# A change to a kernel

A Trainium2 kernel in Tile. Each change is traced through the code before it is run; then its result is given, and at the end why.

## The kernel

This version passes the check below. Parts that the changes do not touch are left out, as marked.

~~~python
from contextlib import ExitStack
import concourse.bass as bass
import concourse.tile as tile
from concourse import mybir
from concourse.masks import make_identity
from concourse._compat import with_exitstack
F32 = mybir.dt.float32
I32 = mybir.dt.int32
AF = mybir.ActivationFunctionType
OP = mybir.AluOpType
AX = mybir.AxisListType
PSUM = bass.MemoryType.PSUM
DRAM = bass.MemoryType.DRAM
P = 128
# ... lines 15 to 22 left out
ET = mybir.EngineType
# ... lines 24 to 49 left out
):
    nc = tc.nc
    N, F = x.shape
    E = src.shape[0]
    NB = (N + P - 1) // P
    NFULL = N // P
    NREM = N - NFULL * P
    CE = 8
# ... lines 58 to 62 left out
    NG = NGF + 1
    GROUPS = [(g * GE, P, CE) for g in range(NGF)] + [(NGF * GE, TP, TCE)]
    RW = 2 * F + 1
    ROWS = 50 * P
# ... lines 67 to 70 left out
    dram = ctx.enter_context(tc.tile_pool(name="dram", bufs=1, space=DRAM))
    p_src = dram.tile([NB * P, F], F32, name="p_src")
    p_dst = dram.tile([NB * P, F], F32, name="p_dst")
# ... lines 74 to 77 left out
    const = ctx.enter_context(tc.tile_pool(name="const", bufs=1))
# ... lines 79 to 86 left out
    nc.vector.tensor_scalar(dump, part, float(N), None, op0=OP.add)
# ... lines 88 to 92 left out
    before = const.tile([P, P], F32, name="before")
    nc.vector.tensor_scalar(before, cols, part, None, op0=OP.is_lt)
# ... lines 95 to 133 left out
    keep = ctx.enter_context(tc.tile_pool(name="keep", bufs=1))
# ... lines 135 to 137 left out
    lof = keep.tile([P, NG, CE], F32, name="lof")
    hif = keep.tile([P, 2, NG, CE], F32, name="hif")
    ew3 = keep.tile([P, NG, CE], F32, name="ew3")
    with tc.tile_pool(name="init", bufs=1) as init, \
            tc.tile_pool(name="initw", bufs=3) as initw, \
            tc.tile_pool(name="initp", bufs=2, space=PSUM) as initp:
# ... lines 144 to 175 left out
        for b0 in range(0, NB, 4):
# ... lines 177 to 189 left out
    with tc.tile_pool(name="eload", bufs=2) as eload, \
            tc.tile_pool(name="egat", bufs=3) as egat, \
            tc.tile_pool(name="ework", bufs=2) as ework, \
            tc.tile_pool(name="eout", bufs=6) as eout, \
            tc.tile_pool(name="ep1", bufs=2, space=PSUM) as ep1, \
            tc.tile_pool(name="ep2", bufs=2, space=PSUM) as ep2, \
            tc.tile_pool(name="ep3", bufs=3, space=PSUM) as ep3:
# ... lines 197 to 220 left out
            earlier = ework.tile([P, 2, CE, P], F32, name="earlier", bufs=1)
# ... lines 222 to 226 left out
            to = ework.tile([P, 2, CE], F32, name="to")
# ... lines 228 to 303 left out
    with tc.tile_pool(name="nload", bufs=2) as nload, \
            tc.tile_pool(name="nwork", bufs=2) as nwork, \
            tc.tile_pool(name="np", bufs=1, space=PSUM) as npp:
        for b0 in range(0, NB, 4):
# ... lines 308 to 346 left out
            py = npp.tile([P, 4, F], F32, name="py")
# ... lines 348 to 354 left out
        for b0 in range(0, NB, CB):
            xb = x1[:, b0:b0 + CB]
            for other, to in ((xb, n2), (attw[:, 0:1].to_broadcast([P, CB, F]), a_t[:, 0]),
# ... lines 358 to 360 left out
                nc.vector.tensor_reduce(to[:, b0:b0 + CB], sq, AX.X, OP.add)
# ... lines 362 to 371 left out
        nc.vector.tensor_scalar(lp, lp, 0.5, None, op0=OP.mult)
# ... lines 373 to 375 left out
        nc.vector.tensor_scalar(se, y2, 1.0 / 7, 1.0 / 5, op0=OP.mult, op1=OP.add)
        nc.vector.tensor_mul(se, se, y2)
        nc.vector.tensor_scalar(se, se, 1.0 / 3, None, op0=OP.add)
        nc.vector.tensor_mul(se, se, y2)
        nc.vector.tensor_scalar(se, se, 1.0, None, op0=OP.add)
# ... lines 381 to 390 left out
    with tc.tile_pool(name="aload", bufs=2) as aload, \
            tc.tile_pool(name="awork", bufs=2) as awork, \
            tc.tile_pool(name="ap1", bufs=3, space=PSUM) as ap1, \
            tc.tile_pool(name="ap2", bufs=1, space=PSUM) as ap2:
        pS = ap2.tile([P, 2, NB], F32, name="pS")
        for g, (e0, n, C) in enumerate(GROUPS):
# ... lines 397 to 404 left out
            for s in range(2):
                nc.vector.tensor_tensor(
                    hot[:n, :C, 1 - s], cols[:n, None, :NB].to_broadcast([n, C, NB]),
                    hif[:n, s, g, :C, None].to_broadcast([n, C, NB]), op=OP.is_equal)
            lo = awork.tile([P, CE, P], F32, name="lo")
            nc.vector.tensor_tensor(
                lo[:n, :C], cols[:n, None, :].to_broadcast([n, C, P]),
                lof[:n, g, :C, None].to_broadcast([n, C, P]), op=OP.is_equal)
# ... lines 413 to 420 left out
            nc.vector.tensor_reduce(lg[:n, :C], pick[:n, :C].rearrange("p c s b -> p c (s b)"),
                                    AX.X, OP.add)
# ... lines 423 to 426 left out
            for c in range(C):
                nc.tensor.matmul(pS, lhsT=lo[:n, c], rhs=hot[:n, c, 1:3],
                                 start=(g == 0 and c == 0), stop=(g == NG - 1 and c == C - 1))
        nc.vector.tensor_copy(att_sum, pS)
    with tc.tile_pool(name="fload", bufs=3) as fload, tc.tile_pool(name="fwork", bufs=2) as fwork:
# ... lines 432 to 435 left out
        nc.vector.tensor_scalar(f1, att_sum[:, 1], 1.0, None, op0=OP.add)
        nc.vector.tensor_mul(f1, f1, s_log)
        n2 = stat.tile([P, NB], F32, name="n2b")
        for b0 in range(0, NB, CB):
# ... lines 440 to 442 left out
            for t, a in zip(t_src, (fa, fb)):
# ... lines 444 to 452 left out
            nc.vector.tensor_reduce(n2[:, sl], sq, AX.X, OP.add)
# ... lines 454 to 465 left out
        nc.vector.tensor_scalar(xn, xn, MAXNORM, None, op0=OP.mult)
        nc.vector.tensor_mul(fac, fac, xn)
        for b0 in range(0, NB, CB):
# ... lines 469 to 472 left out
        nc.sync.dma_start(out[:NFULL * P].rearrange("(b p) f -> p b f", p=P), x1[:, :NFULL])
        nc.sync.dma_start(out[NFULL * P:], x1[:NREM, NFULL])
W = 64
WE = 256
# ... lines 477 to 485 stand in the diff
    return (1, 2, 0)[g % 3] if g % 5 == 0 else None
FIRST = (896, 640)
GENS = ((0, 512, 304), (31, 512, 304), (62, 384, 192), (83, 256, 116))
# ... lines 489 to 514 left out
):
    nc = tc.nc
    with tc.tile_pool(name="verdict", bufs=1) as verdict:
        bad = verdict.tile([1, 1], I32, name="bad")
        window_path(tc, bad, x, src, dst, edge_attr, edge_weight, Wm1, bm1, Wm2, bm2, Wm3, bm3,
                    Wu1, bu1, Wu2, bu2, Wi1, bi1, Wi2, bi2, att_w, att_b, out)
        again = nc.values_load(bad[0:1, 0:1], min_val=0, max_val=1,
                               skip_runtime_bounds_check_because="it is the result of a comparison")
# ... lines 523 to 526 left out
def window_path(ctx, tc, bad, x, src, dst, edge_attr, edge_weight, Wm1, bm1, Wm2, bm2, Wm3, bm3,
# ... lines 528 to 531 left out
    N, F = x.shape
    E = src.shape[0]
    NB = (N + P - 1) // P
    NFULL = N // P
    NREM = N - NFULL * P
    ROWS = 50 * P
# ... lines 538 to 541 left out
    NG = (E + GE - 1) // GE
# ... lines 543 to 545 left out
    assert F == P and 0 < NREM < P and LAST % 2 == 0 and LAST < WE and WE - LAST <= E
    assert N + GE - TAIL + (NG * 4 - NWIN) * 0 > 0 and N + WE - LAST <= ROWS and NG <= P
    LP = LAST // 2
    def windows(g):
        return min(4, NWIN - 4 * g)
    dram = ctx.enter_context(tc.tile_pool(name="dram", bufs=1, space=DRAM))
    p_src = dram.tile([ROWS, F], F32, name="p_src")
# ... lines 553 to 563 stand in the diff
    const = ctx.enter_context(tc.tile_pool(name="const", bufs=1))
    ident = const.tile([P, P], F32, name="ident")
    make_identity(nc, ident)
    part = const.tile([P, 1], F32, name="part")
    nc.gpsimd.iota(part, pattern=[[0, 1]], base=0, channel_multiplier=1,
                   allow_small_or_imprecise_dtypes=True)
    caps = const.tile([P, len(GENS), 8], F32, name="caps")
    dumps = const.tile([P, len(GENS), 2, 8], F32, name="dumps")
    nc.vector.memset(caps[:, :, :3], float(FIRST[0]))
    for j, (_, cap, _) in enumerate(GENS):
        nc.vector.memset(caps[:, j, 3:], float(cap))
        for b0, n, c in ((0, 3, FIRST[0]), (3, 5, cap)):
            nc.gpsimd.iota(dumps[:, j, :, b0:b0 + n], pattern=[[n * P, 2], [P, n]], base=NB * c,
                           channel_multiplier=1, allow_small_or_imprecise_dtypes=True)
    cols = const.tile([P, P], F32, name="cols")
    nc.gpsimd.iota(cols, pattern=[[1, P]], base=0, channel_multiplier=0,
                   allow_small_or_imprecise_dtypes=True)
    cols_b = const.tile([P, P], BF16, name="cols_b")
    nc.vector.tensor_copy(cols_b, cols)
# ... lines 583 to 590 left out
    nc.vector.tensor_scalar(tri, cols, part, None, op0=OP.is_gt)
# ... lines 592 to 596 left out
    nc.vector.tensor_scalar(noff, part, -float(KR), -STEP, op0=OP.add, op1=OP.mult)
# ... lines 598 to 615 left out
    sent = until.enter_context(tc.tile_pool(name="sent", bufs=1, side="right"))
    NL = 12
    lws = [sent.tile([P, F], F32, name=f"lw{i}") for i in range(NL)]
    nc.vector.memset(lws[0], 0.0)
    later(lws[0][KR:KR + RADIAL], Wm1[2 * F:])
# ... lines 621 to 627 left out
    nc.vector.tensor_scalar(third, part.to_broadcast([P, P]), 3.0, None, op0=OP.is_lt)
# ... lines 629 to 660 left out
    keep = ctx.enter_context(tc.tile_pool(name="keep", bufs=1))
    src_i = sent.tile([P, 8, NG], I32, name="src_i")
    rel = sent.tile([P, 8, NG], F32, name="rel")
    hif = keep.tile([P, 2, 8, NG], F32, name="hif")
    lof = keep.tile([P, 8, NG], F32, name="lof")
# ... lines 666 to 672 stand in the diff
    nc.vector.memset(badc, 0.0)
    ZR = 4 * RW
    zrow = const.tile([P, ZR], F32, name="zrow")
    nc.vector.memset(zrow, 0.0)
    def fills(t, cap, lo):
        rows = t[:(NB - 1) * cap].rearrange("(h r) f -> h r f", r=cap)
        c = cap // P
        out_ = [(t[(NB - 1) * cap:NB * cap].rearrange("(p r) f -> p r f", p=P),
                 zrow[:, None, :RW].to_broadcast([P, c, RW]))]
        for r in range(lo, cap, 32):
            n = min(32, cap - r)
            out_.append((rows[:, r:r + n].rearrange("h (i r) f -> h i (r f)", r=4),
                         zrow[:NB - 1, None].to_broadcast([NB - 1, n // 4, ZR])))
        return out_
# ... lines 687 to 691 left out
    ROW5 = len(LATE) * RW
    a_rest = [keep.tile([P, ROW5], F32, name=f"attr{i}") for i in range(3)]
    a_tiles = [(r, t[:, :5 * F].rearrange("p (b f) -> p b f", f=F)) for r, t in zip(as_rows(
        [keep.tile([P, 3, RW], F32, name=f"attr_row{i}") for i in range(3)]), a_rest)]
# ... lines 696 to 700 left out
    def bias_rows(pool, bx, bp):
        b3 = split3(pool, bx, [P, F], "bs")
        sum3, pick3 = (pool.tile([P, F], F32, name=n) for n in ("sum3", "pick3"))
        for i in range(3):
            is_i = pool.tile([P, 1], F32, name="is_i")
            nc.vector.tensor_scalar(is_i, part, float(i), None, op0=OP.is_equal)
            nc.vector.tensor_scalar(pick3 if i else sum3, b3[i], is_i, None, op0=OP.mult)
# ... lines 708 to 713 left out
    attrs, ids = {}, {}
    def extent(g):
        nk = windows(g)
# ... lines 717 to 728 left out
    def load_attr(g):
        nk, nf, ne = extent(g)
        e0 = g * GE
        attr = head, rest = a_tiles[g % 3]
# ... lines 733 to 735 left out
        nc.sync.dma_start(rest[:, 0], first_[1, :, 1])
        if nf < nk:
            nc.vector.memset(rest[:, 2 * nf - 3:2 * nf - 1], 0.0)
            nc.sync.dma_start(rest[:LP, 2 * nf - 3:2 * nf - 1],
                              edge_attr[e0 + nf * WE:e0 + ne].rearrange("(p c) f -> p c f", c=2))
        if nf > 2:
            nc.sync.dma_start(rest[:, 1:2 * nf - 3].rearrange("p (k c) f -> p k c f", c=2),
                              edge_attr[e0 + 2 * WE:e0 + nf * WE].rearrange(
                                  "(k p c) f -> p k c f", k=nf - 2, c=2))
        attrs[g] = attr
    with tc.tile_pool(name="init", bufs=1) as init, \
            tc.tile_pool(name="initw", bufs=3) as initw, \
            tc.tile_pool(name="initp", bufs=2, space=PSUM) as initp:
# ... lines 749 to 753 left out
        raw = init.tile([NG, 2, GE], I32, name="raw")
        R0 = 96
        assert R0 == NG - 2 and NG * GE - E < GE
        nc.gpsimd.iota(raw[R0:, 0, TAIL:], pattern=[[1, GE - TAIL]], base=N, channel_multiplier=0)
        nc.vector.memset(raw[R0:, 1, TAIL:], -1)
        for lo, hi in ((0, 8), (8, 24), (24, NB)):
            nc.sync.dma_start(xs[:112, lo:hi], xv[:112, lo:hi])
            nc.sync.dma_start(xs[112:P - 1, lo:hi], xv[112:, lo:hi])
            nc.sync.dma_start(xs[P - 1:, lo:min(hi, XL)],
                              x[(P - 1) * NB + lo:(P - 1) * NB + min(hi, XL)][None])
        for s, v in enumerate((src, dst)):
            nc.scalar.dma_start(raw[:R0, s], v[:R0 * GE].rearrange("(g e) -> g e", e=GE))
            nc.scalar.dma_start(raw[R0:NG - 1, s], v[None, R0 * GE:(NG - 1) * GE])
            nc.scalar.dma_start(raw[NG - 1:, s, :TAIL], v[None, (NG - 1) * GE:])
        for f in waiting:
            f()
        for t in (p_src, p_dst):
            nc.sync.dma_start(t[NB * P:], zrow[:, :F])
        nc.vector.memset(acc[:, 1], 0.0)
        rawf = init.tile([NG, 2, GE], F32, name="rawf")
        dw = rawf[:, 1].rearrange("g (k e) -> g k e", e=WE)
        mx = init.tile([NG, 4], F32, name="mx")
        gone = init.tile([NG, 4, WE], F32, name="gone")
        base = init.tile([NG, 4], F32, name="base")
        wide = init.tile([NG, 1], F32, name="wide")
        basex = gone[:, :, :P]
        baseb = init.tile([P, 4, NG], F32, name="baseb")
        dst_i = init.tile([P, 8, NG], I32, name="dst_i")
        ti = init.tile([P, 8, NG], I32, name="ti")
# ... lines 783 to 798 left out
        def least():
            nc.vector.tensor_scalar(gone, dw, 0.0, 1e6, op0=OP.is_lt, op1=OP.mult)
            nc.vector.tensor_add(gone, gone, dw)
        def bases():
            nc.vector.tensor_sub(mx, mx, base)
            nc.vector.tensor_scalar(base, base, 0.0, float(ROWS - W), op0=OP.max, op1=OP.min)
            nc.vector.tensor_reduce(wide, mx, AX.X, OP.max)
            nc.vector.tensor_scalar(badc[:NG], wide, float(W), None, op0=OP.is_ge)
            nc.vector.tensor_copy(basex, base[:, :, None].to_broadcast([NG, 4, P]))
        def spread():
            pbase = initp.tile([P, 4, P], F32, name="pi")
# ... lines 810 to 816 stand in the diff
            nc.vector.tensor_sub(rr, rawf[:, 1].rearrange("g (k p c) -> g k c p", k=4, c=2),
                                 base[:, :, None, None].to_broadcast([NG, 4, 2, P]))
            nc.sync.dma_start(row_rel, rr.rearrange("g k c p -> g (k c p)"))
        def upper(s):
            nc.vector.tensor_single_scalar(ti, (src_i, dst_i)[s], 7, OP.arith_shift_right)
            nc.vector.tensor_copy(hif[:, s], ti)
        def rest():
            nc.vector.tensor_single_scalar(ti, src_i, P - 1, OP.bitwise_and)
            nc.vector.tensor_copy(lof, ti)
            nc.vector.tensor_scalar(behind, hif[:, 0, :, NG - 1], float(NB), 1e4,
                                    op0=OP.is_ge, op1=OP.mult)
            nc.vector.tensor_add(hif[:, 0, :, NG - 1], hif[:, 0, :, NG - 1], behind)
        def begins():
            for b0, b1, lo, hi_, cap in [(0, 3, 0, NG, FIRST[0])] + [
                    (3, 8, GENS[j][0], GENS[j + 1][0] if j + 1 < len(GENS) else NG, GENS[j][1])
                    for j in range(len(GENS))]:
                nc.vector.tensor_scalar(first[:, b0:b1, lo:hi_], hif[:, 0, b0:b1, lo:hi_], float(cap),
                                        None, op0=OP.mult)
        def copy_lws():
            for lw in lws[1:]:
                nc.vector.tensor_copy(lw, lws[0])
        def lower(s):
            rb = init.tile([NG, 4, 2, P], BF16, name="rb", bufs=2)
            nc.scalar.copy(rb, raw[:, s].rearrange("g (k p c) -> g k c p", k=4, c=2))
            nc.scalar.dma_start(row_lo[:, s], rb.rearrange("g k c p -> g (k c p)"))
        pieces = [
# ... lines 843 to 845 left out
            lambda: nc.vector.tensor_reduce(mx, dw, AX.X, OP.max),
            least,
            lambda: nc.vector.tensor_reduce(base, gone, AX.X, OP.min),
            bases, spread, relative, lambda: turn(1), lambda: upper(0), lambda: upper(1), rest, begins,
# ... lines 850 to 853 left out
        tabs = [t[:NB * P].rearrange("(p r) f -> p r f", r=NB) for t in (p_src, p_dst)]
        rounds = [(b0, min(4, NB - b0)) for b0 in range(0, NB, 4)]
        def turn_x(r):
            if r < len(rounds):
# ... lines 858 to 861 left out
                nc.scalar.copy(xT[:, b0:b0 + nb], pt[:, :nb])
        clear_sums = [lambda i=i, lo=lo: nc.scalar.copy(
            acc[:, i, lo:lo + 800].rearrange("p (a b) -> p a b", a=2),
            zrow[:, None, :400].to_broadcast([P, 2, 400])) for i in (0, 2) for lo in range(0, ROWS, 800)]
        turn_x(0)
        for s in range(2):
# ... lines 868 to 871 left out
            for r, (b0, nb) in enumerate(rounds):
# ... lines 873 to 880 left out
                at = b0 % 8
                if s == 0:
                    nc.vector.tensor_copy(pj_sb[:, at:at + nb], pj[:, :nb])
                else:
                    nc.scalar.copy(pj_sb[:, at:at + nb], pj[:, :nb])
                    if r < 8:
                        clear_sums.pop(0)()
                if r % 2 or r == len(rounds) - 1:
                    lo = b0 - at
                    nc.sync.dma_start(tabs[s][:, lo:lo + at + nb], pj_sb[:, :at + nb])
                if s or r >= 3:
                    for _ in range(1):
# ... lines 893 to 898 left out
    with tc.tile_pool(name="ework", bufs=2, reuse_waits="tile") as ework, \
            tc.tile_pool(name="ep1", bufs=2, reuse_waits="tile", space=PSUM) as ep1, \
            tc.tile_pool(name="ep2", bufs=2, reuse_waits="tile", space=PSUM) as ep2, \
            tc.tile_pool(name="ep3", bufs=2, reuse_waits="tile", space=PSUM) as ep3, \
            tc.tile_pool(name="eslot", bufs=1, reuse_waits="tile", space=PSUM) as eslot:
        gas, feats, hots, hid1, hid2, sums, his = ({} for _ in range(7))
        counts = ework.tile([P, 2, NB], F32, name="counts", bufs=1)
        nc.vector.memset(counts, 0.0)
        befores = [ework.tile([P, 10, NB], BF16, name=f"before{i}", bufs=1) for i in range(2)]
        for t in befores:
            nc.vector.memset(t, 0.0)
# ... lines 910 to 919 stand in the diff
            if g not in gas:
                gas[g] = egat.tile([P, 8, F], F32, name="ga")
            for b in bs:
                if b < 2 * windows(g):
# ... lines 924 to 926 left out
        def prepare(g, half):
            nk = windows(g)
            near = ids[g]
            if half == 0:
                hi = ework.tile([P, 8, NB], BF16, name="hi")
                nc.vector.tensor_tensor(hi, cols_p[:, None, :NB].to_broadcast([P, 8, NB]),
                                        hif[:, 0, :, g, None].to_broadcast([P, 8, NB]),
# ... lines 934 to 941 left out
                feats[g] = ework.tile([P, 4, 2, P], F32, name="feat")
# ... lines 943 to 945 left out
            k0, k1 = 2 * half, min(2 * half + 2, nk)
            nc.vector.tensor_scalar(feat[:KR, k0:k1], nd[:, k0:k1], part[:KR], None, op0=OP.is_equal)
            if half == 0:
# ... lines 949 to 952 left out
        def rank(g):
            nc.tensor.matmul(ranks, lhsT=ones_b, rhs=befores[g % 2], start=True, stop=False)
            for at, b0, n in ((0, 0, 3), (4, 3, 5)):
                nc.tensor.matmul(ranks[:, at:at + n], lhsT=tri, rhs=his[g][:, b0:b0 + n], start=False,
                                 stop=b0 > 0)
        def place(g):
            j = stretch(g)
            prod = ework.tile([P, 8, NB], F32, name="prods", bufs=1)
            hi = his.pop(g)
            for q, (b0, n, at) in enumerate(((0, 3, 0), (3, 5, 4))):
                nc.vector.tensor_add(ranks[:, at:at + n], ranks[:, at:at + n],
                                     counts[:, q:q + 1].to_broadcast([P, n, NB]))
                nc.vector.tensor_mul(prod[:, b0:b0 + n], ranks[:, at:at + n], hi[:, b0:b0 + n])
            nc.vector.tensor_add(counts, counts, ranks[:, 3:10:6])
            slot = ework.tile([P, 8], F32, name="slot")
            nc.vector.tensor_reduce(slot, prod, AX.X, OP.add)
            over = ework.tile([P, 8], F32, name="over")
            nc.vector.tensor_tensor(over, slot, caps[:, j], op=OP.is_ge)
# ... lines 971 to 976 stand in the diff
                    most = ework.tile([P, 1], F32, name="most")
                    nc.vector.tensor_reduce(most, counts[:, q], AX.X, OP.max)
                    nc.vector.tensor_scalar(most, most, float(cap), None, op0=OP.is_gt)
                    nc.vector.tensor_tensor(badc, badc, most, op=OP.max)
                    nc.vector.tensor_reduce(most, counts[:, q, :NB - 1], AX.X, OP.min)
                    nc.vector.tensor_scalar(most, most, float(lo), None, op0=OP.is_lt)
                    nc.vector.tensor_tensor(badc, badc, most, op=OP.max)
                    nc.vector.memset(counts[:, q], 0.0)
        def hot_of(g):
            nk = windows(g)
            hot = ework.tile([P, 8, W], F32, name="hot")
            nc.vector.tensor_tensor(
                hot[:, :2 * nk], cols_p[:, None, :W].to_broadcast([P, 2 * nk, W]),
                rel[:, :2 * nk, g, None].to_broadcast([P, 2 * nk, W]), op=OP.is_equal)
            hot_b = ework.tile([P, 4, W], BF16, name="hot_b")
            nc.vector.tensor_add(hot_b[:, :nk], hot[:, :2 * nk:2], hot[:, 1:2 * nk:2])
            hots[g] = hot, hot_b
        def weigh(g):
            n = 2 * windows(g)
            prod = ework.tile([P, 8, F], F32, name="prod", bufs=1)
            for a, b0, b1 in ((attrs[g][0], 0, 3), (attrs[g][1], 3, n)):
                nc.vector.tensor_mul(prod[:, b0:b1], a[:, :b1 - b0, :F],
                                     beside[:, 3:4].to_broadcast([P, b1 - b0, F]))
            nc.vector.tensor_reduce(ew3[:, :n, g], prod[:, :n], AX.X, OP.add)
        def part_of(i):
            g, k0 = i // 2, i % 2 * 2
            return g, k0, min(2, windows(g) - k0) if 0 <= g < NG else 0
        def layer1(i):
            g, k0, kk = part_of(i)
# ... lines 1006 to 1008 left out
            for j in range(2 * kk):
                nc.tensor.matmul(pa[:, j], lhsT=gas[g][:, 2 * k0 + j], rhs=ident, is_transpose=True,
                                 start=j == 0, stop=False)
            for k in range(kk):
                nc.tensor.matmul(pa[:, 2 * k:2 * k + 2], lhsT=lws[(4 * g + k0 + k) % NL],
                                 rhs=feats[g][:, k0 + k], start=False, stop=k == kk - 1)
            hid1[i] = ework.tile([F, 4, P], F32, name="h1")
            nc.scalar.activation(hid1[i][:, :2 * kk], pa[:, :2 * kk], AF.Silu, bias=bm1c)
        def layer2(i):
            g, k0, kk = part_of(i)
# ... lines 1019 to 1026 left out
            hid2[i] = ework.tile([P, 4, F], F32, name="h2")
            nc.scalar.activation(hid2[i][:, :nb], pb[:, :nb], AF.Silu)
        def sum_up(i):
            g, k0, kk = part_of(i)
# ... lines 1031 to 1034 left out
            head, rest = attrs[g]
            ps = ep3.tile([P, 2, 3, W], F32, name="ps")
            for k in range(kk):
                for c in range(2):
                    b = 2 * (k0 + k) + c
                    nc.tensor.matmul(ps[:, k, 0], lhsT=h2[:, 2 * k + c], rhs=hot[:, b],
                                     start=k == 0 and c == 0, stop=False)
                    nc.tensor.matmul(ps[:, k, 1], lhsT=head[:, b, :F] if b < 3 else rest[:, b - 3],
                                     rhs=hot[:, b], start=False, stop=False)
            nc.tensor.matmul(ps[:, :kk, 2], lhsT=ones_b, rhs=hot_b[:, k0:k0 + kk],
                             start=False, stop=True)
            sums[i] = ps
        def add_up(i):
            g, k0, kk = part_of(i)
            if kk <= 0:
# ... lines 1050 to 1059 stand in the diff
            pt = ep1.tile([F, 4, P], F32, name="pa")
            for q, w in enumerate((wm3, wu2)):
                nc.tensor.transpose(pt[:, q], w, ident)
            nc.vector.tensor_copy(turned, pt[:, :2])
        def multiply():
# ... lines 1065 to 1073 left out
            nc.vector.tensor_reduce(wsum, attw[:, :2], AX.X, OP.add)
        extra = {12: turn, 14: multiply, 16: lambda: bias_rows(ework, bi2x, bi2p)}
        load_rows(0)
        load_rows(1)
        for g in range(2):
            gather(g, range(8))
        prepare(0, 0)
# ... lines 1081 to 1086 stand in the diff
                if half == 0 and g + 2 < NG:
                    load_rows(g + 2)
                if half == 0 and g + 2 < NG:
# ... lines 1090 to 1096 stand in the diff
                    scatter(g, early(g, half), attrs[g][0][:, early(g, half)])
                layer1(i)
                if i in extra:
                    extra[i]()
# ... lines 1101 to 1105 left out
                if g < NG and half == 0:
                    hot_of(g)
                if g + 1 < NG:
                    prepare(g + 1, half)
                    if half:
                        place(g + 1)
                if g < NG and half == 1:
                    weigh(g)
# ... lines 1114 to 1120 stand in the diff
    ordered.close()
    until.close()
    moved = ctx.enter_context(tc.tile_pool(name="moved", bufs=1, reuse_waits="tile"))
# ... lines 1124 to 1132 stand in the diff
        nonlocal n_middle
        if n_middle == len(middle):
            return
        t = r_tiles[n_middle % 4]
        bs = middle[n_middle]
        n_middle += 1
        for i, (g, b) in enumerate(bs):
            k, c = divmod(b, 2)
            e0 = g * GE + k * WE
            assert e0 + WE <= E
            nc.sync.dma_start(t[:, i, :F], edge_attr[e0:e0 + WE].rearrange("(p c) f -> p c f", c=2)[:, c])
        at = [b * NG + g for g, b in bs]
        if len(bs) == 3 and at[1] - at[0] == at[2] - at[1] > 0:
            nc.scalar.copy(t[:, :3, F + 2], lof.rearrange("p b g -> p (b g)")[:, at[0]:at[2] + 1:at[1] - at[0]])
        else:
            for i, (g, b) in enumerate(bs):
                nc.scalar.copy(t[:, i, F + 2:F + 3], lof[:, b, g:g + 1])
# ... lines 1150 to 1169 left out
            nc.sync.dma_start(los[g].rearrange("p s b e -> p (s b e)"),
                              row_lo[g].rearrange("s e -> (s e)").partition_broadcast(P))
    with tc.tile_pool(name="nwork", bufs=2, reuse_waits="tile") as nwork, \
            tc.tile_pool(name="np", bufs=1, reuse_waits="tile", space=PSUM) as npp, \
# ... lines 1174 to 1180 stand in the diff
        base_w = nwork.tile([P, NW], I32, name="base_w", bufs=1)
        nc.vector.tensor_copy(base_w, pbx)
        bits = nwork.tile([P, NW], I32, name="bits", bufs=1)
        bits_f = nwork.tile([P, NW], F32, name="bits_f", bufs=1)
# ... lines 1185 to 1188 left out
        nc.vector.tensor_scalar(second, bits_f, part, None, op0=OP.is_gt)
        nc.vector.tensor_single_scalar(bits, base_w, 7, OP.arith_shift_right)
        nc.vector.tensor_copy(bits_f, bits)
        for q in range(2):
            nc.vector.tensor_scalar(up[:, q], bits_f, float(q), part, op0=OP.add, op1=OP.is_equal)
        for b0 in range(0, NB, 4):
# ... lines 1195 to 1204 left out
            for _ in range(3):
# ... lines 1206 to 1219 left out
            nc.scalar.copy(xT[:, :nb], px[:, :nb])
# ... lines 1221 to 1235 left out
            py = npp.tile([P, 4, F], F32, name="py", bufs=2)
# ... lines 1237 to 1244 left out
            for s in range(2):
# ... lines 1246 to 1248 left out
                nc.vector.tensor_reduce(dots[:, s, b0:b0 + nb], sq[:, :nb], AX.X, OP.add)
        for _ in range(len(middle)):
# ... lines 1251 to 1253 left out
        nc.vector.scalar_tensor_tensor(shift, mv[:, :, 0], -1.0, rstd, op0=OP.mult, op1=OP.mult)
        a_t = stat.tile([P, 2, NB], F32, name="a_t")
        for s in range(2):
            nc.vector.tensor_mul(a_t[:, s], dots[:, s], rstd)
            nc.vector.scalar_tensor_tensor(a_t[:, s], shift, wsum[:, s:s + 1], a_t[:, s],
                                           op0=OP.mult, op1=OP.add)
# ... lines 1260 to 1262 left out
        nc.scalar.activation(pn, pn, AF.Sqrt, scale=float(F))
# ... lines 1264 to 1271 left out
        nc.vector.tensor_scalar(lp, lp, 0.5, None, op0=OP.mult)
# ... lines 1273 to 1275 left out
        nc.vector.tensor_scalar(se, y2, 1.0 / 7, 1.0 / 5, op0=OP.mult, op1=OP.add)
        nc.vector.tensor_mul(se, se, y2)
        nc.vector.tensor_scalar(se, se, 1.0 / 3, None, op0=OP.add)
        nc.vector.tensor_mul(se, se, y2)
        nc.vector.tensor_scalar(se, se, 1.0, None, op0=OP.add)
# ... lines 1281 to 1307 left out
    S = F + 2
    NE = LATE[0]
    att_sum = node.tile([P, NB], F32, name="att_sum")
    sums_ = acc[:, 0, :NB * S].rearrange("p (b f) -> p b f", f=S)
    AT = [(first_t, FIRST[0])] + [(t, g[1]) for t, g in zip(lates, GENS)]
    BR = 12
    def plan():
        left = [list(range(NB)) for _ in GENS]
        since = [0] + [g[0] + 3 for g in GENS[1:]] + [NG]
        todo = {}
        for it in range(NG + 1):
            there = [i for i in range(len(GENS)) if since[i] <= it]
            pace = sum(len(left[i]) * AT[i][1] // P for i in there) / max(1, since[len(there)] - it)
            rows = 0
            us = todo[it] = []
            for i in there:
                c = AT[i][1] // P
                while left[i] and rows < pace and rows + c <= BR:
                    h = left[i].pop(0)
# ... lines 1327 to 1331 left out
        assert not any(left)
        return todo
    todo = plan()
    with tc.tile_pool(name="bwork", bufs=2, reuse_waits="tile") as bwork, \
            tc.tile_pool(name="bp", bufs=3, reuse_waits="tile", space=PSUM) as bp:
        n_load = 0
        def bucket_load(us):
            nonlocal n_load
            at = n_load % 4 * BR * RW
            n_load += 1
            bts = []
            for i, h0, nh in us:
                t, cap = AT[i]
                c = cap // P
                bt = acc[:, 2, at:at + nh * c * RW].rearrange("p (h c f) -> p h c f", h=nh, f=RW)
                at += nh * c * RW
                nc.sync.dma_start(
                    bt.rearrange("p h c f -> p h (c f)"),
                    t[h0 * cap:(h0 + nh) * cap].rearrange("(h p c) f -> p h (c f)", p=P, c=c))
                bts.append(bt)
            return bts
        def bucket_hot(us, bts):
            ohs = bwork.tile([P, BR, P], F32, name="oh")
            out_, at = [], 0
            for (i, h0, nh), bt in zip(us, bts):
                c = bt.shape[2]
                oh = ohs[:, at:at + nh * c].rearrange("p (h c) e -> p h c e", h=nh)
                at += nh * c
                nc.vector.tensor_tensor(
                    oh.rearrange("p h c e -> p (h c) e"), cols_p[:, None, :].to_broadcast([P, nh * c, P]),
                    bt.rearrange("p h c f -> p (h c) f")[:, :, F + 2, None].to_broadcast([P, nh * c, P]),
# ... lines 1363 to 1365 left out
        def bucket_mm(us, bts, ohs):
            pbs = []
            for (i, h0, nh), bt, oh in zip(us, bts, ohs):
                c = bt.shape[2]
                for a in range(0, nh, 2):
                    pb = bp.tile([P, 2, S], F32, name="pb")
                    n = min(2, nh - a)
                    for h in range(n):
                        for j in range(c):
                            nc.tensor.matmul(pb[:, h], lhsT=oh[:, a + h, j], rhs=bt[:, a + h, j, :S],
                                             start=j == 0 and h == 0, stop=j == c - 1 and h == n - 1)
                    pbs.append((i, h0 + a, n, pb))
            return pbs
        def bucket_add(pbs):
            for i, h0, n, pb in pbs:
                t = sums_[:, h0:h0 + n]
                if i == 0:
                    nc.scalar.copy(t, pb[:, :n])
                else:
                    nc.vector.tensor_add(t, t, pb[:, :n])
        with tc.tile_pool(name="awork", bufs=2, reuse_waits="tile") as awork, \
                tc.tile_pool(name="ap1", bufs=3, reuse_waits="tile", space=PSUM) as ap1, \
                tc.tile_pool(name="ap2", bufs=1, reuse_waits="tile", space=PSUM) as ap2, \
                tc.manual_schedule():
            pS = ap2.tile([P, NB], F32, name="pS")
            rows_, hot, pgs, atts = ({} for _ in range(4))
            loaded, ohs = {}, {}
            def load_late(g):
                if g >= NG:
                    return
                n = 2 * windows(g)
# ... lines 1397 to 1405 left out
                if nf < windows(g):
# ... lines 1407 to 1409 left out
            def one_hots(g):
                if g >= NG:
                    return
                n = 2 * windows(g)
# ... lines 1414 to 1416 left out
                nc.vector.tensor_tensor(
                    hi[:, :n, :NB], cols_p[:, None, :NB].to_broadcast([P, n, NB]),
                    hif[:, 0, :n, g, None].to_broadcast([P, n, NB]), op=OP.is_equal)
                hot[g] = ohT, hi
            def look_up(g):
# ... lines 1422 to 1425 left out
                for b in range(2 * windows(g)):
# ... lines 1427 to 1431 left out
            def logits(g):
                n = 2 * windows(g)
# ... lines 1434 to 1436 left out
                nc.vector.tensor_reduce(lg[:, :n], pick[:, :n], AX.X, OP.add)
                nc.vector.tensor_add(lg[:, :n], lg[:, :n], ew3[:, :n, g])
                nc.scalar.activation(rows_[g][:, :n - NE, F + 1], lg[:, NE:n], AF.Sigmoid, bias=attb)
                nc.scalar.copy(rows_[g][:, :n - NE, F + 2], lof[:, NE:n, g])
                atts[g] = awork.tile([P, NE], F32, name="att", bufs=3)
                nc.scalar.activation(atts[g], lg[:, :NE], AF.Sigmoid, bias=attb)
            def move(g):
                t = rows_.pop(g)
                for b in [b for b in (4, 6, 3, 5, 7) if b < 2 * windows(g)]:
                    scatter(g, b, t[:, b - NE])
            def weigh_one_hots(g):
                hi = hot.pop(g)[1]
                lo = awork.tile([P, NE, P], F32, name="lo")
                nc.vector.tensor_tensor(lo, cols_p[:, None, :].to_broadcast([P, NE, P]),
                                        lof[:, :NE, g, None].to_broadcast([P, NE, P]), op=OP.is_equal)
                at = awork.tile([P, NE, NB], F32, name="at")
                nc.vector.tensor_mul(at, hi[:, :NE, :NB],
                                     atts.pop(g)[:, :, None].to_broadcast([P, NE, NB]))
                return lo, at
            def sum_up(g, lo, at):
                for b in range(NE):
                    nc.tensor.matmul(pS, lhsT=lo[:, b], rhs=at[:, b],
                                     start=g == 0 and b == 0, stop=g == NG - 1 and b == NE - 1)
            a_rows = r_tiles + as_rows([bwork.tile([P, len(LATE), RW], F32, name=f"attr_more{i}", bufs=1)
# ... lines 1461 to 1486 left out
            assert max(it for it in todo if todo[it]) < NG + 1
            nc.vector.tensor_copy(att_sum, pS)
        with tc.tile_pool(name="fwork", bufs=2, reuse_waits="tile") as fwork, \
                tc.tile_pool(name="fp", bufs=1, reuse_waits="tile", space=PSUM) as fp:
# ... lines 1491 to 1597 left out
~~~

## The check

Each version is built for the chip and then run in the instruction-level simulator with its race detector on. The run must end, and the outputs must be finite and agree with the reference within bounds. A version can fail by a data race, a semaphore race, a deadlock, NaN or inf, wrong values, a read of memory that it has not written, or a refusal by the build. The simulator fills memory that was never written with NaN and refuses most reads of bytes that still belong to an earlier tile. Tile gives a tile its slot at its first write; tiles of one tag take their slots in the order in which the code first writes them, while other ready work may be reordered; a deadlock over slots is found when the kernel is built.

## Change 1, to the kernel above

~~~diff
--- before.py
+++ after.py
@@ -477,9 +477,9 @@
 RW = 132
 EARLY = ((1, 2), (0, 2), (0, 1))
 LATE = (3, 4, 5, 6, 7)
-LAG = 6
+CLEARED = 26
 def early(g, half):
-    if g < LAG or left(g) == EARLY[g % 3][half]:
+    if left(g) == EARLY[g % 3][half]:
         return None
     return EARLY[g % 3][half]
 def left(g):
@@ -553,11 +553,13 @@
     p_dst = dram.tile([ROWS, F], F32, name="p_dst")
     first_t = dram.tile([NB * FIRST[0] + 6 * P, RW], F32, name="early")
     lates = [dram.tile([NB * cap + 10 * P, RW], F32, name=f"late{j}") for j, (_, cap, _) in enumerate(GENS)]
-    early_of = dram_disjoint_views(first_t[:, :], 6)
+    *early_of, early_end = dram_disjoint_views(first_t[:, :], 7)
     lates_of = [dram_disjoint_views(t[:, :], 10) for t in lates]
     def stretch(g):
         return sum(g >= lo for lo, _, _ in GENS) - 1
     def table_of(g, b):
+        if b < 3 and g == CLEARED:
+            return first_t[:, :]
         return early_of[b + g % 2 * 3] if b < 3 else lates_of[stretch(g)][b - 3 + g % 2 * 5]
     row_lo = dram.tile([NG, 2, GE], BF16, name="row_lo")
     row_rel = dram.tile([NG, GE], BF16, name="row_rel")
@@ -666,7 +668,7 @@
     to_i = keep.tile([P, 8, NG], I32, name="to_i")
     ew3 = keep.tile([P, 8, NG], F32, name="ew3")
     first = sent.tile([P, 8, NG], F32, name="first")
-    base_i = keep.tile([1, 4, NG], I32, name="base_i")
+    base_i = keep.tile([1, NG, 4], I32, name="base_i")
     badc = keep.tile([P, 1], F32, name="badc")
     acc = keep.tile([P, 3, ROWS], F32, name="acc")
     nc.vector.memset(ew3, 0.0)
@@ -810,7 +812,7 @@
             for k in range(4):
                 nc.tensor.matmul(pbase[:, k, :NG], lhsT=basex[:, k], rhs=ident[:NG, :NG],
                                  start=True, stop=True)
-            nc.vector.tensor_copy(base_i, pbase[:1, :, :NG])
+            nc.vector.tensor_copy(base_i.rearrange("o g k -> o k g"), pbase[:1, :, :NG])
             nc.vector.tensor_copy(baseb, pbase[:, :, :NG])
         def relative():
             rr = init.tile([NG, 4, 2, P], BF16, name="rr")
@@ -910,10 +912,11 @@
         slots = eslot.tile([P, 512], F32, name="slots")
         ranks = slots[:, :10 * NB].rearrange("p (b h) -> p b h", h=NB)
         def load_rows(g):
+            _, at = nc.values_load_multi_w_load_instructions(
+                base_i[0:1, g, :windows(g)], engines=(ET.SP,), min_val=0, max_val=ROWS - W,
+                skip_runtime_bounds_check_because="clamped")
             for k in range(windows(g)):
-                at = nc.values_load(base_i[0:1, k, g:g + 1], engines=(ET.SP,), min_val=0,
-                                    max_val=ROWS - W, skip_runtime_bounds_check_because="clamped")
-                nc.sync.dma_start(lws[(4 * g + k) % NL][:W], p_dst[bass.ds(at, W)])
+                nc.sync.dma_start(lws[(4 * g + k) % NL][:W], p_dst[bass.ds(at[k], W)])
         def gather(g, bs):
             if g >= NG:
                 return
@@ -971,6 +974,11 @@
             nc.vector.tensor_add(slot, slot, first[:, :, g])
             nc.vector.scalar_tensor_tensor(slot, over, 1e6, slot, op0=OP.mult, op1=OP.add)
             nc.vector.tensor_tensor(to_i[:, :, g], slot, dumps[:, j, g % 2], op=OP.min)
+            if g == CLEARED:
+                most = ework.tile([P, 1], F32, name="most")
+                nc.vector.tensor_reduce(most, counts[:, 0], AX.X, OP.max)
+                nc.vector.tensor_scalar(most, most, float(FIRST[1]), None, op0=OP.is_gt)
+                nc.vector.tensor_tensor(badc, badc, most, op=OP.max)
             for q, (end, cap, lo) in enumerate((
                     (NG,) + FIRST, (GENS[j + 1][0] if j + 1 < len(GENS) else NG,) + GENS[j][1:])):
                 if g + 1 == end:
@@ -1050,10 +1058,10 @@
                 return
             ps = sums.pop(i)
             for k in range(kk):
-                at = nc.values_load(base_i[0:1, k0 + k, g:g + 1], engines=(ET.DVE,), min_val=0,
+                at = nc.values_load(base_i[0:1, g, k0 + k:k0 + k + 1], engines=(ET.DVE,), min_val=0,
                                     max_val=ROWS - W, skip_runtime_bounds_check_because="clamped")
                 nc.vector.tensor_add(acc[:, :, bass.ds(at, W)], acc[:, :, bass.ds(at, W)], ps[:, k])
-        clear = [f for t, cap, lo in [(first_t,) + FIRST] + [(t,) + g[1:] for t, g in zip(lates, GENS)]
+        clear = [f for t, cap, lo in [(early_end,) + FIRST] + [(t,) + g[1:] for t, g in zip(lates, GENS)]
                  for f in fills(t, cap, lo)]
         turned = ework.tile([F, 2, P], F32, name="turned", bufs=1)
         def turn():
@@ -1081,6 +1089,7 @@
         rank(0)
         prepare(0, 1)
         place(0)
+        nc.scalar.copy(attrs[0][0][:, :, F + 2], lof[:, :3, 0])
         for g in range(NG + 2):
             for half in range(2):
                 i = 2 * g + half
@@ -1090,7 +1099,7 @@
                     load(g + 2)
                 if half == 0 and g + 1 < NG:
                     load_attr(g + 1)
-                if clear and (g < LAG - 1 or i % 4 == 0):
+                if clear and i >= 4 and i % 4 == 0:
                     nc.sync.dma_start(*clear.pop(0))
                 gather(g + 2, range(4 * half, 4 * half + 4))
                 if g < NG and early(g, half) is not None:
@@ -1114,7 +1123,7 @@
                 sum_up(i - 2)
                 if g + 1 < NG and half == 0:
                     rank(g + 1)
-                if LAG <= g + 1 < NG and half == 1:
+                if g + 1 < NG and half == 1:
                     nc.scalar.copy(attrs[g + 1][0][:, :, F + 2], lof[:, :3, g + 1])
         assert not clear
     of_edges.close()
@@ -1124,9 +1133,7 @@
     r_tiles = as_rows([t.rearrange("p (b f) -> p b f", f=RW) for t in
                        a_rest + [moved.tile([P, ROW5], F32, name="attr_last")]])
     middle = [[(g0 + i, i) for i in range(min(3, NG - g0))] for g0 in range(0, NG, 3)]
-    middle += [[(g0 + i, b) for i, b in t] for g0 in range(0, LAG, 3)
-               for t in (((0, 1), (1, 2), (2, 0)), ((2, 1), (0, 2), (1, 0)))]
-    rest = [(g, left(g)) for g in range(LAG, NG) if left(g) is not None]
+    rest = [(g, left(g)) for g in range(NG) if left(g) is not None]
     middle += [rest[i:i + 3] for i in range(0, len(rest), 3)]
     n_middle = 0
     def move_middle():
@@ -1174,7 +1181,7 @@
             tc.manual_schedule(engines={ET.SP, ET.Pool}):
         NW = 4 * NG
         base_f = nwork.tile([P, NW], F32, name="bits", bufs=1)[:1]
-        nc.vector.tensor_copy(base_f, base_i.rearrange("o k g -> o (k g)"))
+        nc.vector.tensor_copy(base_f.rearrange("o (k g) -> o k g", g=NG), base_i.rearrange("o g k -> o k g"))
         pw_ = npp.tile([F, 4, P], F32, name="pu")
         pbx = pw_.rearrange("p a b -> p (a b)")[:, :NW]
         nc.tensor.matmul(pbx, lhsT=ones, rhs=base_f, start=True, stop=True)
~~~

### Trace

1. The hunks in order.
 - `LAG` goes and `CLEARED = 26` comes; `early` is now live from g = 0.
 - `first_t` gets seven views, and `table_of` returns the whole table at g = 26.
 - `base_i` is reshaped to [1, NG, 4], with its writer in `spread` following.
 - `load_rows` uses one multi-value load on SP.
 - `place` gains a check on `counts[:, 0]` at g = 26, tag `most`.
 - `add_up` indexes the new `base_i`; the `first_t` clears go through `early_end`.
 - A copy fills column F + 2 of group 0 before the loop.
 - Clears run at i >= 4, i % 4 == 0, and the in-loop column copy loses its LAG bound.
 - `middle` loses the entries for g < 6, and `rest` starts at 0.
 - `base_f` is copied with both sides rearranged.

2. `base_i`. The writer is `nc.vector.tensor_copy(base_i.rearrange("o g k -> o k g"), pbase[:1, :, :NG])`. Both sides have shape [1, 4, NG], and the later steps are element steps on partition 0. This is a VectorE read of PSUM into SBUF, which is legal. `R0 == NG - 2` with R0 = 96 gives NG = 98. `add_up` reads `base_i[0:1, g, k0 + k:k0 + k + 1]`, the same element as before. `base_f` has 392 elements viewed as [1, 4, 98], so its order k*98 + g is unchanged. These uses agree.

3. `load_rows`. `base_i[0:1, g, :windows(g)]` is a contiguous run of up to four int32 values. For g = 0 the list has four entries, used as `at[0]` to `at[3]`, and the last group takes `windows(97)`. Could SP run short of registers? The body of the helper is not printed, and four values per call are plausible. The loads read bytes that `spread` wrote long before. Nothing printed points to a failure.

4. Column F + 2 and coverage. Is the column written before the first scatter? `nc.scalar.copy(attrs[0][0][:, :, F + 2], lof[:, :3, 0])` stands before the loop, and the in-loop copy at half = 1 writes group g + 1. Group 1 is therefore filled at i = 1 and scattered from i = 2. For g = 0, `left(0)` is 1, so `early(0, 0)` is None and `early(0, 1)` is 2. The three blocks of group 0 go to `middle` (0, 0), `rest` (0, 1) and the scatter (0, 2). For g = 1 they are (1, 1), then scatters of 0 and 2. Every early block is still delivered once.

5. The number of clears. `fills(first_t, 896, 640)` gives one fill of the last bucket plus (896 - 640)/32 = 8 strips, 9 in all. The late tables give 1 + 7, 1 + 7, 1 + 6 and 1 + 5, which is 29, for 38 in total. The pops happen at i = 4, 8, ..., 196, which is 49 chances, so `assert not clear` holds. The nine `first_t` fills leave at i = 4 to 36, before g = 26 (i = 52). The late fills still go through the whole tables `t`, so Tile's order there is unchanged.

6. The guard at g = 26. Can a scatter with g <= 26 reach a row that a strip zeroes? Strips cover rows 640 to 895 of buckets 0 to NB - 2. `place(26)` has already added group 26 into `counts`, and a maximum above 640 sets `badc`. So slots stay below 640 unless the flag fires. `left(26)` is None because 26 % 5 = 1, so blocks 0 and 1 are scattered through `first_t[:, :]`, which overlaps all seven views. That orders them after the clears, and later scatters after them. The strips close.

7. The ninth fill is different: `out_ = [(t[(NB - 1) * cap:NB * cap].rearrange(...), zrow...)]`. It zeroes all 896 rows of the last bucket, slots from 0, not just slots from 640. The guard's bound of 640 says nothing about those. It stands first in `clear`, so it is popped at i = 4. Has anything been scattered into that bucket by then?

8. Run from g = 0. The scatter of (0, 2) is issued at i = 1; (1, 0) and (1, 2) at i = 2 and 3; then (2, 0) at i = 4, in the loop text after the pop. The row is `first`, which is `hif * cap`, plus the slot counted from 0. A source node in bucket NB - 1 therefore lands at row (NB - 1)*896 + 0, 1, 2 and so on. `NREM > 0` means the last bucket holds real nodes. Since `to_i` carries rows of the whole table and `fills` slices `early_end` up to `NB * cap`, the views must span the same table rather than seven separate pieces.

9. Which comes last, the zero or the row? At i = 4, `load_attr(3)` stands before the pop on SP. It refills `a_tiles[3 % 3]`, the tile that scatter (0, 2) reads, so its load waits for that scatter. The Trainium skill's DMA page says waits are served on the issuing sequencer before dispatch. The head load is in left-out lines, but `attr = head, rest = a_tiles[g % 3]` shows the reuse. The clear then follows group 0's scatter, and rows it wrote in the last bucket become zero.

10. Groups 1 and 2. `load_attr(4)`, which would wait for group 1's scatters, is issued only at i = 6. With `early_end` declared apart from `early_of`, Tile adds no edge between the clear and those scatters. The same skill page says nothing orders DMAs except the completion semaphore. This is a genuine unordered overlap on any last-bucket row. Whether the detector sees it depends on how it treats indirect rows and declared-disjoint views, which is not printed.

11. Is the lost row put back? `bucket_load` later reads `first_t`, and `bucket_mm` sums rows by the one-hot of column F + 2. A zeroed row adds nothing, and `middle` carries only other blocks. The checks look at `counts`, which a clear of rows in the table does not change, so the erased rows leave `badc` at 0. The sums for nodes of the last bucket lack those edges. In the old code the clear ran before any early scatter, through the whole `first_t`, which ordered it.

12. The new check's operands. `tensor_reduce`, `tensor_scalar` and the max stay in SBUF fp32 on VectorE, and the tile has the same shape as the existing `most`. Nothing here blocks the build.

13. Weighing. Slots, shapes, registers and the 640-row guard show no failure. The whole-bucket fill at i = 4 erases rows scattered from i = 1 onward: for group 0 by an ordered sequence, for group 1 by an unordered one. The erased rows are zero and finite, so the forecast is wrong sums at last-bucket nodes. A data race report on the group 1 rows is the nearest alternative.

Verdict before the run: it gives wrong values (chance of passing: 12 in 100).

### Result

The version failed with a data race.

~~~text
RaceCondition: Single-core race (core 0)
WRITE(early_65) without proper synchronization with prior op WRITE(early_65) that updates DMASW6_49 to 96, but this WRITE only waited on DMASW6_49 >= 80. Both are SDMA packets (numbered per (queue, engine) ring, over the whole run, in the order their producers registered them): prior is packet #46 on SWDGE queue 0 (qPoolDynamic) engine 14; current is packets on HWDGE queue of SP (qSPDynamicHW) engines 0,1,2,3,4,5,6,7,8,9,10,11,12,13,14,15 (#72 on engine 0): different DMA queues, and nothing but a waited semaphore orders packets across queues. Remedy: wait the earlier DMA's semaphore before iss [cut]
Prior Instruction I-910 :  PL DMACopy wait:S[Activation_49]>=51 out=[dt.float32@early_65_set:[[132, 44672], [1, 132]]] in=[dt.float32@attr_row1_184_set:[[396, 128], [1, 132]], dt.int32@to_i_170_set+1:[[784, 128], [1, 1]], R[Pool_last_index_908]] queue=qPoolDynamic mode=Copy oob_is_err=True cce_op=AluOpType.bypass single_packet=False ant_dge_precooked=False  update:S[DMASW6_49]+=16
Current Instruction I-1047 :  SP DMACopy wait:S[DMAHW1_49]>=160 out=[dt.float32@early_65_set+5677056:[[132, 896], [1, 1], [1, 132]]] in=[dt.float32@zrow_178_set:[[528, 128], [0, 7], [1, 132]]] queue=qSPDynamicHW mode=Copy oob_is_err=True cce_op=AluOpType.bypass single_packet=False ant_dge_precooked=False  update:S[DMAHW1_49]+=16
~~~

## Trying a fix

Steps 9 and 10 found it: I-1047 zeroes seven rows per partition from 5677056 = 48*896*132, the last bucket, through `early_end`; I-910 is group 1's scatter from `attr_row1`. The fill waits for no count of 96. Issued through `first_t` before every scatter, it orders them behind it.

~~~diff
--- before.py
+++ after.py
@@ -1090,4 +1090,6 @@
         prepare(0, 1)
         place(0)
+        clear.pop(0)
+        nc.sync.dma_start(*fills(first_t, *FIRST)[0])
         nc.scalar.copy(attrs[0][0][:, :, F + 2], lof[:, :3, 0])
         for g in range(NG + 2):
~~~

The whole-table name overlaps every scatter's view, so each scatter waits for the last bucket's zeros. The eight strips stay on `early_end`, on rows from 640 up that the guard at g = 26 protects, and 37 pops fit in 49 chances. The risks are a later race that the stop at I-1047 hid, and that a slice of `first_t` might not meet the declared views, although the passing kernel cleared through such slices. Chance of passing: 83 in 100.

The patched version passed the check.

The run confirms that filling the last bucket through `first_t` before the loop closes the race; the patched version was not run on a chip. It cures the fault and keeps the rest of the change. One fill of 38 gives up its place in the loop, so no early scatter can run ahead of it. The eight strips still go through `early_end`: their safety rests on row ranges and the guard, and the run reported nothing there.

## Why change 1 failed

The rule that decides is on the Trainium skill's DMA page: only a waited completion semaphore orders DMAs of two queues. Tile adds no such wait between views that were declared disjoint. Before the change, `g < LAG` held the early scatters back behind this fill, and the fill's whole-table name made them wait for it. A chip could be harmed where an edge scattered ahead of the clear has its source in the last bucket, since its row could be wiped; the inputs are not printed, so that is likely (not run).

The trace in hindsight. Steps 7 to 10 reached the real pair, including group 1's unordered scatter. Step 13 then went wrong: it ranked "wrong sums at last-bucket nodes" first and left the race as "the nearest alternative". Wrong values are found only when the outputs are compared, while the race detector works during the run, so the overlap that the trace had itself found is met first.

Step 10's hedge, that detection "depends on how it treats indirect rows and declared-disjoint views", was no ground for demoting it: a declaration to Tile adds no wait, and the check names data races as failures.

Step 9 closed group 0's scatter through the reload of its tile, yet that scatter reads the head part, whose load is left out, so that ordering is only likely. Step 6's "The strips close" holds by the rows: the strips also go through `early_end`, so Tile adds no wait between them and the scatters before g = 26. The patched version keeps them there and passed. The second fault, the erasure of rows already scattered, is absent from the patched version too, because the last bucket is zeroed ahead of every early scatter. The counts 9, 29, 38 and 49 hold; one of the 38 now leaves before the loop.

To carry over. When a clear goes under a declared-disjoint view, or scatters move to the other side of it, check each fill's row range against every scatter, earlier or later, that no wait orders with it, the odd whole-bucket fill included. If an overlap has no semaphore between the queues, forecast the race ahead of the wrong values it also causes.
